# A change to a kernel

A Trainium2 kernel in raw Bass. Each change is traced through the code before it is run; then its result is given, and at the end why.

## The inputs

The reference program's inputs, by name, type and shape:

~~~text
L0_attn_x: float32 [4, 512, 512]
L0_attn_wq_a: float32 [128, 512]
L0_attn_q_a_ln_w: float32 [128]
L0_attn_wq_b: float32 [4096, 128]
L0_attn_wkv_a: float32 [96, 512]
L0_attn_kv_a_ln_w: float32 [32]
L0_attn_wkv_b: float32 [6144, 32]
L0_attn_wo: float32 [512, 4096]
L0_ffn_w_gate: float32 [1376, 512]
L0_ffn_w_up: float32 [1376, 512]
L0_ffn_w_down: float32 [512, 1376]
L0_c: float32 [4, 512]
L0_wmod: float32 [512, 3072]
~~~

## The kernel

This version passes the check below. Parts that the changes do not touch are left out, as marked.

~~~python
from contextlib import ExitStack
import concourse.bass as bass
from concourse import mybir
F32 = mybir.dt.float32
F32R = mybir.dt.float32r
I32 = mybir.dt.int32
BF16 = mybir.dt.bfloat16
ALU = mybir.AluOpType
ACT = mybir.ActivationFunctionType
AX = mybir.AxisListType
P = 128
B, S, D = 4, 512, 512
H, NOPE, ROPE, VD, KVR, QR = 32, 64, 64, 128, 32, 128
HALF = ROPE // 2
I = 1376
TC = S // P
KC = D // P
IC = (I + P - 1) // P
HG = 4
G = H // HG
QD = KVR + ROPE
QW = HG * QD
QA = QR + KVR + ROPE
TRI = P * TC * (TC + 1) // 2
ONE = 1
NEG = -3.0e38
EPS_LN, EPS_RMS, EPS_BIT = 1e-5, 1e-6, 1e-5
MSCALE = 0.1 * 4.852030263919617 + 1.0
SCALE = (NOPE + ROPE) ** -0.5 * MSCALE * MSCALE
SC_ORDER = [3, 2, 0, 1]
SC_BANK = {3: (0, 0), 2: (1, 0), 0: (1, 384), 1: (0, 0)}
P_OFF = {3: 0, 2: 512, 0: 896, 1: 1024}
T_OFF = {0: 0, 1: 512, 3: 896, 2: 1024}
ACT_COLS = 1024
DVE_AFTER = {1: (0, 1), 2: (2, 3), 5: (4,), 6: (5,)}
ROW_BANK = (4, 5, 0, 1)
def rows_of(ic):
    return min(P, I - ic * P)
def adaln_block(nc, x, wa, wqn, wkn, wqp, wv, wo, wg, wu, wd, qln, kvln, cT, wmod, cos, sin2, out, mod_dram):
    top = [(nc.sbuf_base + 31) // 32 * 32]
    def place(name, shape, dt=F32, at=None):
        size = 2 if dt is BF16 else 4
        for n in shape[1:]:
            size *= n
        off = top[0] if at is None else at
        t = nc.alloc_sbuf_tensor_at(name, list(shape), dt, offset=off)
        end = (off + size + 31) // 32 * 32
        assert end <= nc.sbuf_usable_end, name
        if at is None:
            top[0] = end
        return t, end
    ident, _ = place("ident", (P, P))
# ... lines 53 to 57 left out
    below, _ = place("below", (P, 2, KC * I // 4), at=e)
    g_sb, _ = place("g_sb", (P, G, D))
# ... lines 60 to 63 left out
    gate_raw, _ = place("gate_raw", (P, KC, I), at=top[0])
    gate_w, _ = place("gate_w", (P, KC, I), F32R)
    up_raw, _ = place("up_raw", (P, KC, I), at=top[0])
    up_w, _ = place("up_w", (P, KC, I), F32R)
    down_raw, _ = place("down_raw", (P, IC, D), at=top[0])
    down_w, _ = place("down_w", (P, IC, D), F32R)
    bit, _ = place("bit", (P, 32))
# ... lines 71 to 73 left out
    ut_sb, _ = place("ut_sb", (P, TC, 2 * D))
    wkn_t, _ = place("wkn_t", (NOPE, H, KVR), at=top[0])
    ga_sb, _ = place("ga_sb", (P, D))
# ... lines 77 to 89 left out
    rb, e = place("rb", (P, 2, TC, HG, KVR), at=e)
    pr, e = place("pr", (P, 2, TRI), at=e)
    pts, e = place("pts", (P, HG, TRI), at=e)
    rsb, e = place("rsb", (P, S), at=e)
    qs, e = place("qs", (P, 2, TC, HG, QD), at=e)
    stat, e = place("stat", (P, 64), at=e)
    wo_g, e = place("wo_g", (P, HG, D), at=e)
    wv_g, e = place("wv_g", (P, HG, KVR), at=e)
    below_p, e = place("below_p", (P, 2, IC * D // H), BF16, at=e)
    xn, e = place("xn", (P, TC, D), at=shared)
    h2, e = place("h2", (P, KC, S), at=e)
    xn_a, hT = xn, h2
    stage, _ = place("stage", (P, 2, KC, 2 * D), at=e)
    h2_hi, e = place("h2_hi", (P, KC, S), F32R, at=e)
    h2_lo, e = place("h2_lo", (P, KC, S), F32R, at=e)
# ... lines 105 to 115 left out
    ps = ctx.enter_context(nc.psum_tensor("ps", [P, 8, 512], F32))
    def sem(name):
        return ctx.enter_context(nc.semaphore(name))
# ... lines 119 to 137 left out
    g_done = sem("g_done")
    below_done = sem("below_done")
    tern_done = sem("tern_done")
    su_sum = sem("su_sum")
    su_sumps = sem("su_sumps")
    su_bit = sem("su_bit")
    su_tern = sem("su_tern")
# ... lines 145 to 172 left out
    qg_abs = sem("qg_abs")
    qg_rot = sem("qg_rot")
    qs_done = sem("qs_done")
    q_tr = sem("q_tr")
    qh_done = sem("qh_done")
    ql_done = sem("ql_done")
    s_done = sem("s_done")
    s_red = sem("s_red")
# ... lines 181 to 184 left out
    pts_dve = sem("pts_dve")
    rs_done = sem("rs_done")
    rb_done = sem("rb_done")
    av_done = sem("av_done")
    r_done = sem("r_done")
    rsb_done = sem("rsb_done")
    ut_done = sem("ut_done")
# ... lines 192 to 204 left out
    def alone(eng):
        eng.sem_inc(waits_passed, 1)
    x_v = x.rearrange("b (t p) d -> b p t d", p=P)
    out_v = out.rearrange("b (t p) d -> b p t d", p=P)
    N_CHAIN_A, N_CHAIN_C = 50, 48
# ... lines 210 to 223 left out
    def linker(eng, chain, base):
        n = [0]
        def link(ins):
            n[0] += 1
            ins.then_inc(chain, 1)
        def linked():
            eng.wait_ge(chain, base + n[0])
        return n, link, linked
    def pe_rows(pe, bb, half, pair):
        pe.wait_ge(xa_done, (bb + 1) * TC)
        for k in range(2 * half, 2 * half + 2):
            for t in range(TC):
                m = pe.transpose(ps[:, pair + k % 2, t * P:(t + 1) * P], xn_a[:, t, k * P:(k + 1) * P], ident[:])
            m.then_inc(tra_done, 1)
    def pe_latents(pe, bb, pair):
        pe.wait_ge(hT_done, (bb + 1) * KC)
        for t in range(TC):
            for k in range(KC):
                m = pe.matmul(ps[:, pair + t // 2, (t % 2) * 256:(t % 2) * 256 + QA], hT[:, k, t * P:(t + 1) * P],
                              wa_sb[:, k, :], start=(k == 0), stop=(k == KC - 1))
        m.then_inc(qa_ps, 1)
    def pe_latents_t(pe, bb, pair):
        pe.wait_ge(tok_done, (bb + 1) * 2)
        for t in range(TC):
            m = pe.transpose(ps[:, pair, t * P:(t + 1) * P], qtok[:, t, :], ident[:])
        m.then_inc(lat_tr, 1)
        for t in range(TC):
            m = pe.transpose(ps[0:QD, pair + 1, t * P:(t + 1) * P], kt_sb[:, t, :], ident[:])
        m.then_inc(lat_tr, 1)
    def act_rows(act, bb, half, pair):
        if half == 0:
            act.wait_ge(moda_done, bb + 1)
        for k in range(2 * half, 2 * half + 2):
            act.wait_ge(tra_done, bb * KC + k + 1)
            act.activation(hT[:, k, :], ps[:, pair + k % 2, :], ACT.Identity, bias=mod_a[:, 0, k:k + 1],
                           scale=mod_a[:, 1, k:k + 1]).then_inc(hT_done, 1)
    def act_latents(act, bb, pair):
        act.wait_ge(qa_ps, bb + 1)
        act.activation(qa_sb[:].rearrange("p (a t) n -> p a t n", a=2),
                       ps[:, pair:pair + 2, :].rearrange("p a (t n) -> p a t n", t=2)[:, :, :, 0:QA],
                       ACT.Copy).then_inc(qa_done, 1)
    def act_latents_t(act, bb, pair):
        act.wait_ge(lat_tr, bb * 2 + 1)
        act.activation(qnT[:], ps[:, pair, :], ACT.Copy, scale=qln_sb[:, 0:1]).then_inc(qnT_done, 1)
        act.wait_ge(lat_tr, bb * 2 + 2)
        act.activation(k_hi[0:QD, :], ps[0:QD, pair + 1, :], ACT.Copy).then_inc(kh_done, 1)
    def dve_projections(dve, bb):
        n, link, linked = linker(dve, chain_a, bb * N_CHAIN_A)
        mv = small_a[:, 24:32].rearrange("p (t e) -> p t e", e=2)
        def modulation():
            dve.tensor_copy(mod_a[:], mod_all[:, 0:2, :, bb]).then_inc(moda_done, 1)
        def statistics():
            dve.wait_ge(x_in, (bb + 1) * 16)
            for t in range(TC):
                link(dve.bn_stats(small_a[:, 6 * t:6 * t + 6], x_sb[:, t, :]))
        def root():
            linked()
            alone(dve)
            for t in range(TC):
                link(dve.bn_aggr(small_a[:, 24 + 2 * t:26 + 2 * t], small_a[:, 6 * t:6 * t + 6]))
            linked()
            rsqrt(dve, link, linked, small_a[:, 32:36], mv[:, :, 1], small_a[:, 64:68], small_a[:, 72:76], EPS_LN)
        def rows():
            for t in range(TC):
                dve.tensor_scalar(xn_a[:, t, :], x_sb[:, t, :], small_a[:, 24 + 2 * t:25 + 2 * t],
                                  small_a[:, 32 + t:33 + t], ALU.subtract, ALU.mult).then_inc(xa_done, 1)
        def norms():
            dve.wait_ge(qa_done, bb + 1)
            for t in range(TC):
                link(dve.tensor_tensor_reduce(scr[:, t, :], qa_sb[:, t, 0:QR], qa_sb[:, t, 0:QR], 1.0 / QR, 0.0,
                                              ALU.mult, ALU.add, small_a[:, 40 + t:41 + t]))
                link(dve.tensor_tensor_reduce(krot[:, 0, t, 0, :], qa_sb[:, t, QR:QR + KVR],
                                              qa_sb[:, t, QR:QR + KVR], 1.0 / KVR, 0.0,
                                              ALU.mult, ALU.add, small_a[:, 44 + t:45 + t]))
            linked()
            rsqrt(dve, link, linked, small_a[:, 48:56], small_a[:, 40:48], small_a[:, 64:72], small_a[:, 72:80],
                  EPS_RMS)
        def latents():
            for t in range(TC):
                link(dve.tensor_scalar(qtok[:, t, :], qa_sb[:, t, 0:QR], small_a[:, 48 + t:49 + t], None, ALU.mult))
                link(dve.scalar_tensor_tensor(kt_sb[:, t, 0:KVR], qa_sb[:, t, QR:QR + KVR],
                                              small_a[:, 52 + t:53 + t], kvln_sb[:], ALU.mult, ALU.mult))
            xk = qa_sb[:, :, QR + KVR:QA].rearrange("p t (e j) -> p t e j", e=2)
            link(dve.tensor_tensor(krot[:, 0], xk, cos_sb[:].unsqueeze(2).broadcast_to((P, TC, 2, HALF)), ALU.mult))
            link(dve.tensor_tensor(krot[:, 1], xk, sin_sb[:], ALU.mult))
            linked()
            dve.tensor_tensor(kt_sb[:, :, KVR:KVR + HALF], krot[:, 0, :, 0], krot[:, 1, :, 1],
                              ALU.add).then_inc(tok_done, 1)
            dve.tensor_tensor(kt_sb[:, :, KVR + HALF:QD], krot[:, 0, :, 1], krot[:, 1, :, 0],
                              ALU.add).then_inc(tok_done, 1)
            assert n[0] == N_CHAIN_A, n[0]
        return [modulation, statistics, root, rows, norms, latents]
    def dve_key_low(dve, bb, pair):
        dve.wait_ge(kh_done, bb + 1)
        dve.tensor_tensor(k_lo[0:QD, :], ps[0:QD, pair + 1, :], k_hi[0:QD, :].bitcast(F32),
                          ALU.subtract).then_inc(kl_done, 1)
    with nc.Block() as block:
# ... lines 321 to 353 left out
        def _(pool):
            pool.memset(ident[:], 0.0).then_inc(su_id, 1)
            pool.memset(ones[:], 1.0).then_inc(su_id, 1)
            pool.memset(mask[:], 0.0).then_inc(su_id, 1)
            pool.memset(down_raw[:, IC - 1, :], 0.0).then_inc(su_pad, 1)
            pool.wait_ge(su_id, 3)
            pool.affine_select(out=ident[:], in_=ident[:], compare_op=ALU.not_equal, fill=1.0, base=0,
                               pattern=[[-1, P]], channel_multiplier=1).then_inc(su_id, 1)
            pool.affine_select(out=mask[:], in_=mask[:], compare_op=ALU.is_ge, fill=NEG, base=S - P,
                               pattern=[[-1, S]], channel_multiplier=1).then_inc(su_id, 1)
# ... lines 364 to 367 left out
            def sums(n, raw, need):
                act.wait_ge(su_w[n], need)
                flat = raw[:].rearrange("p a b -> p (a b)")
                q = flat.shape[1] // 4
                for i in range(4):
                    if 4 * n + i >= 1:
                        act.wait_ge(su_sum, 4 * n + i)
                    act.activation(junk[:].bitcast(BF16)[:, 0:q], flat[:, i * q:(i + 1) * q], ACT.Abs,
                                   accum_out=bit[:, 4 * n + i:4 * n + i + 1]).then_inc(su_sum, 1)
            def queries(i):
                act.wait_ge(su_wqps, i + 1)
                act.activation(wq_sb[:].rearrange("p (g a n) -> p g a n", g=G, a=3)[:, 4 * i:4 * i + 4, 0, :],
                               ps[:, 3 - i, :].rearrange("p (g n) -> p g n", g=4), ACT.Copy).then_inc(su_wqsb, 1)
# ... lines 381 to 391 left out
        def _(pe):
            def modulation(i):
                pe.wait_ge(su_stage[i % 2], 16 * (i // 2 + 1))
                for n in range(2):
                    if 2 * i + n >= 2:
                        pe.wait_ge(su_modsb, 2 * i + n - 1)
                    for k in range(KC):
                        m = pe.matmul(ps[0:B, n, :], cs_t[:, k * B:(k + 1) * B], stage[:, i % 2, k, n * D:(n + 1) * D],
                                      start=(k == 0), stop=(k == KC - 1))
                    m.then_inc(su_modps, 1)
            def weight_sum(n):
                pe.wait_ge(su_sum, 4 * n + 4)
                pe.matmul(ps[:, 0, n * 4:n * 4 + 4], ones[:], bit[:, 4 * n:4 * n + 4], start=True,
                          stop=True).then_inc(su_sumps, 1)
# ... lines 406 to 418 left out
            def queries(i):
                for h in range(i * H // 4, (i + 1) * H // 4):
                    m = pe.matmul(ps[:, 3 - h // 16, (h % 16) * KVR:(h % 16 + 1) * KVR], wqn_t[:, h, :],
                                  wkn_t[:, h, :], start=True, stop=True)
                if i % 2 == 1:
                    m.then_inc(su_wqps, 1)
# ... lines 425 to 434 left out
            for n in (1, 2):
                pe.wait_ge(su_bit, 5 * n - 4)
                weight_sum(n)
        @block.vector
        def _(dve):
            dve.wait_ge(su_exp, 1)
            dve.tensor_scalar(ce_t, ce_t, 1.0, None, ALU.add).then_inc(su_silu, 1)
            dve.wait_ge(su_silu, 1)
            dve.reciprocal(cs_t, ce_t).then_inc(su_silu, 1)
            dve.wait_ge(su_silu, 2)
            dve.tensor_tensor(cs_t, cs_t, c_t, ALU.mult).then_inc(su_silu, 1)
            def modulation(i):
                dve.wait_ge(su_modps, i + 1)
                dve.tensor_copy(mrow[:, i, :], ps[0:B, i % 2, :]).then_inc(su_modsb, 1)
            def thresholds(n):
                dve.wait_ge(su_sumps, n + 1)
                dve.tensor_reduce(bit[:, 12 + n:13 + n], ps[:, 0, n * 4:n * 4 + 4], AX.X, ALU.add).then_inc(su_bit, 1)
                dve.wait_ge(su_bit, n * 5 + 1)
                dve.tensor_scalar(bit[:, 15 + n:16 + n], bit[:, 12 + n:13 + n], 1.0 / (I * D), None,
                                  ALU.mult).then_inc(su_bit, 1)
                dve.wait_ge(su_bit, n * 5 + 2)
                dve.tensor_scalar(bit[:, 18 + n:19 + n], bit[:, 15 + n:16 + n], EPS_BIT, 0.5, ALU.add,
                                  ALU.mult).then_inc(su_bit, 1)
                if n == 0:
                    dve.tensor_copy(bit[:, 24:25], bit[:, 15:16]).then_inc(su_bit, 1)
                else:
                    dve.tensor_tensor(bit[:, 24 + n:25 + n], bit[:, 23 + n:24 + n], bit[:, 15 + n:16 + n],
                                      ALU.mult).then_inc(su_bit, 1)
                dve.wait_ge(su_bit, n * 5 + 3)
                dve.tensor_scalar(bit[:, 21 + n:22 + n], bit[:, 18 + n:19 + n], -1.0, None, ALU.mult).then_inc(su_bit, 1)
            def ternary_gate():
                rf, wf = (a[:].rearrange("p a b -> p (a b)") for a in (gate_raw, gate_w))
                q = rf.shape[1] // 4
                for i in range(4):
                    sl = slice(i * q, (i + 1) * q)
                    if i >= 2:
                        dve.wait_ge(su_tern, 2 * i - 2)
                    dve.tensor_scalar(below[:, i % 2, :], rf[:, sl], bit[:, 21:22], None, ALU.is_lt).then_inc(su_tern, 1)
                    dve.wait_ge(su_tern, 2 * i + 1)
                    dve.scalar_tensor_tensor(wf[:, sl], rf[:, sl], bit[:, 18:19], below[:, i % 2, :],
                                             ALU.is_gt, ALU.subtract).then_inc(su_tern, 1)
            shifts, statistics, root, rows, norms, latents = dve_projections(dve, 0)
            statistics()
            root()
            rows()
            for i in range(6):
# ... lines 481 to 484 left out
            scales = mod_all[:].rearrange("p (e f) k b -> p e f (k b)", f=2)[:, :, 1, :]
            dve.tensor_scalar(scales, scales, 1.0, None, ALU.add).then_inc(su_modall, 1)
            dve.wait_ge(su_modall, 2)
            shifts()
            gates = mrow[:].rearrange("b (e f) n -> b e f n", e=2)[:, :, 2, :]
            size = mrow[:].rearrange("b (e f) n -> b e f n", e=2)[:, :, 0, :]
            dve.scalar_tensor_tensor(size, gates, -1.0, gates, ALU.mult, ALU.max).then_inc(su_gate, 1)
            dve.wait_ge(su_gate, 1)
            dve.tensor_scalar(gates, gates, 0.0, 2.0, ALU.is_ge, ALU.mult).then_inc(su_gate, 1)
            dve.wait_ge(su_gate, 2)
            dve.tensor_scalar(gates, gates, -1.0, None, ALU.add).then_inc(su_gate, 1)
            dve.wait_ge(su_gate, 3)
            dve.scalar_tensor_tensor(gates, size, 0.25, gates, ALU.max, ALU.mult).then_inc(su_gate, 1)
            thresholds(0)
            dve.wait_ge(su_bit, 5)
            ternary_gate()
            norms()
            dve.wait_ge(su_const, 64)
            latents()
            dve_key_low(dve, 0, 6)
            thresholds(1)
            thresholds(2)
            dve.wait_ge(su_bit, 15)
            dve.wait_ge(su_tern, 8)
    def low(eng, b, t):
        eng.wait_ge(h2hi_done, b * TC + t + 1)
        cols = slice(t * P, (t + 1) * P)
        eng.tensor_tensor(h2_lo[:, :, cols], h2[:, :, cols], h2_hi[:, :, cols].bitcast(F32),
                          ALU.subtract).then_inc(h2lo_done, 1)
    def steps(eng, b, step):
        with eng.Fori(0, H // 8 - 1) as it:
            for j in range(8):
                step(b * H + it * 8, b * G + it * 2, it * 2, j, False)
        it = H // 8 - 1
        for j in range(8):
            step(b * H + it * 8, b * G + it * 2, it * 2, j, True)
    def batches(eng, batch):
        batch(0, True, True)
        with eng.Fori(1, B - 1) as b:
            batch(b, True, False)
        batch(B - 1, False, False)
    START = [("Q", 0), ("Q", 1), ("Q", 2), ("X", 0), ("Q", 3), ("S", 0)]
    def ffn_order(with_next):
        if not with_next:
            return [("F", ic) for ic in range(IC)]
        return [("F", 0), ("F", 1), ("F", 2), ("F", 3), ("R", 0), ("R", 1), ("F", 4), ("L", 0), ("F", 5), ("F", 6),
                ("F", 7), ("T", 0), ("F", 8), ("Q", 0), ("Q", 1), ("F", 9), ("X", 0), ("Q", 2), ("F", 10), ("Q", 3),
                ("S", 0)]
    def parts_of(i):
        return range(2 * i, min(2 * i + 2, 7))
    with nc.Block() as block:
        @block.sync
        def _(sp):
            def batch(b, with_next, first):
                if first:
                    with sp.Fori(0, G) as g:
                        sp.wait_ge(gw_used, ONE + g)
                        alone(sp)
                        sp.dma_start(wo_g[:], wo[:, bass.ds(g * HG, HG), :]).then_inc(gw_in, 16)
                        sp.dma_start(wv_g[:], wv[:, bass.ds(g * HG, HG), :]).then_inc(gw_in, 16)
                if with_next:
# ... lines 546 to 559 left out
            def rotate(pb, p, G_par, tc, first):
                pool.wait_ge(qg_rot, ONE + (pb + p + 1) * 2)
                if not first:
                    pool.wait_ge(q_tr, ONE + pb + 4 * (p // 4 - 1))
                r = rot[:, p % 2]
                o = qs[:, G_par, tc]
                pool.tensor_tensor(o[:, :, KVR:KVR + HALF], r[:, 0, 0], r[:, 1, 1], ALU.add).then_inc(qs_done, 1)
                pool.tensor_tensor(o[:, :, KVR + HALF:QD], r[:, 0, 1], r[:, 1, 0], ALU.add).then_inc(qs_done, 1)
            def batch(b, with_next, first):
                def step(ub, gb, gl, j, last):
                    pool.wait_ge(rs_done, ub + j + 1)
                    alone(pool)
                    pool.tensor_copy(rb[:, j // 4, :, j % 4, :],
                                     stat[:, 32 + 4 * (j % 4):36 + 4 * (j % 4)].unsqueeze(2).broadcast_to((P, TC, KVR))
                                     ).then_inc(rb_done, 1)
                    p = j + 7
                    if not (last and p >= 8):
                        rotate(ub, p, (p // 4) % 2, p % 4, False)
# ... lines 578 to 591 left out
        def _(act):
            def q_abs(ub, p, first, bank=7):
                act.wait_ge(qg_rot, ONE + (ub + p + 1) * 2)
                if not first:
                    act.wait_ge(q_tr, ONE + ub + 4 * (p // 4 - 1))
                act.activation(qs[:, (p // 4) % 2, p % 4, :, 0:KVR],
                               ps[:, bank, 0:HG * KVR].rearrange("p (h c) -> p h c", h=HG), ACT.Copy).then_inc(qg_abs, 1)
            def q_high(ub, v, bank=5):
                act.wait_ge(q_tr, ONE + ub + v + 1)
                if v >= 1:
                    act.wait_ge(s_done, ONE + (ub + v - 1) * 4)
                act.activation(q_hi[0:QD, v % 2, :], ps[0:QD, bank, :], ACT.Copy).then_inc(qh_done, 1)
            def exps(ub, x_):
                act.wait_ge(negm, ub + x_ + 1)
                for i, qc in enumerate(SC_ORDER):
                    n = (qc + 1) * P
                    pp = pr[:, x_ % 2, P_OFF[qc]:P_OFF[qc] + n]
                    m = act.activation(pp, pp, ACT.Exp, bias=stat[:, 8 + 4 * (x_ % 2) + qc:9 + 4 * (x_ % 2) + qc],
                                       scale=SCALE, accum_out=stat[:, 16 + 4 * (x_ % 4) + qc:17 + 4 * (x_ % 4) + qc])
                m.then_inc(p_done, 1)
            def batch(b, with_next, first):
                exps(b * H, 0)
                q_high(b * H, 2)
                def step(ub, gb, gl, j, last):
                    g = j // 4
                    if not (last and j + 1 >= 8):
                        exps(ub, j + 1)
                    act.wait_ge(pt_done, ub + j + 1)
                    act.wait_ge(av_done, ONE + gb + g)
                    act.activation(pts[:, j % 4, 0:ACT_COLS],
                                   ps[:, 2:5, :].rearrange("p a n -> p (a n)")[:, 0:ACT_COLS],
                                   ACT.Copy).then_inc(pts_act, 1)
                    if not (last and j + 3 >= 8):
                        q_high(ub, j + 3)
                    if first and j % 4 == 1:
                        act.wait_ge(gw_used, ONE + gb + g + 1)
                        act.activation(g_sb[:, bass.ds(gl + g, 1), :], ps[:, 6:7, :], ACT.Copy).then_inc(g_done, 1)
                    if j % 4 == 3:
                        act.wait_ge(r_done, gb + g + 1)
                        act.activation(rsb[:], ps[:, 6, :], ACT.Copy).then_inc(rsb_done, 1)
                    if not (last and j + 7 >= 8):
                        q_abs(ub, j + 7, False)
                steps(act, b, step)
                act.wait_ge(modc_done, b + 1)
                for t in range(TC):
                    act.wait_ge(trc_done, b * TC + t + 1)
# ... lines 638 to 642 left out
                    act.wait_ge(h2_done, b * TC + t + 1)
                    act.activation(h2_hi[:, :, cols], h2[:, :, cols], ACT.Copy).then_inc(h2hi_done, 1)
                for n, (kind, ic) in enumerate(ffn_order(with_next)):
                    pair = 4 + 2 * (n % 2)
# ... lines 647 to 649 left out
                    M = rows_of(ic)
                    act.wait_ge(gate_ps, b * IC + ic + 1)
                    if ic >= 2:
                        act.wait_ge(in_done, ONE + b * IC + ic - 1)
                    act.activation(gcopy[0:M, ic % 2, :], ps[0:M, pair, :], ACT.Copy).then_inc(gc_done, 1)
                    act.wait_ge(in_done, ONE + b * IC + ic + 1)
                    if ic >= 2:
                        act.wait_ge(dn_used, b * (IC - 1) + ic - 1)
                    act.activation(i_hi[0:M, ic % 2, :], inter[0:M, ic % 2, :], ACT.Copy).then_inc(ihi_done, 1)
            def piece(bb, kind, i, pair):
                if kind == "R":
# ... lines 661 to 675 left out
        def _(pe):
            def q_gen(ub, p, gl, bank=None):
                if bank is None:
                    bank = 7
                    pe.wait_ge(qg_abs, ONE + ub + p)
                    pe.wait_ge(qg_rot, ONE + (ub + p) * 2)
                tc = p % 4
                w = wq_sb[:, bass.ds((gl + p // 4) * QW, QW)]
                pe.matmul(ps[:, bank, 0:QW], qnT[:, tc * P:(tc + 1) * P], w, start=True,
                          stop=True).then_inc(qg_done, 1)
            def q_transpose(ub, v, bank=None):
                pe.wait_ge(qs_done, (ub + 4 * (v // 4) + 4) * 2)
                pe.wait_ge(qg_abs, ONE + ub + 4 * (v // 4) + 4)
                if bank is None:
                    bank = 5
                    pe.wait_ge(qh_done, ONE + ub + v)
                    pe.wait_ge(ql_done, ONE + ub + v)
                for tc in range(TC):
                    m = pe.transpose(ps[0:QD, bank, tc * P:(tc + 1) * P], qs[:, (v // 4) % 2, tc, v % 4, :], ident[:])
                m.then_inc(q_tr, 1)
            def scores(ub, w, chunks, base=0, again=True):
                if 3 in chunks:
                    pe.wait_ge(qh_done, ONE + ub + w + 1)
                    pe.wait_ge(ql_done, ONE + ub + w + 1)
                    if base == 0:
                        pe.wait_ge(s_red, ONE + (ub + w) * 4)
                elif again:
                    pe.wait_ge(s_red, ONE + (ub + w) * 4 + 1)
                for qc in chunks:
                    bank, off = SC_BANK[qc]
                    n = (qc + 1) * P
                    o = ps[:, base + bank, off:off + n]
                    q = slice(qc * P, (qc + 1) * P)
                    pe.matmul(o, q_hi[0:QD, w % 2, q], k_hi[0:QD, 0:n], start=True, stop=False)
                    pe.matmul(o, q_hi[0:QD, w % 2, q], k_lo[0:QD, 0:n], start=False, stop=False)
                    pe.matmul(o, q_lo[0:QD, w % 2, q], k_hi[0:QD, 0:n], start=False, stop=True).then_inc(s_done, 1)
# ... lines 712 to 730 left out
            def free(bb, kind, i):
                if kind == "F":
                    pe.wait_ge(in_done, ONE + (bb - 1) * IC + i + 1)
                elif kind == "R":
                    pe.wait_ge(hT_done, bb * KC + 2 * i + 2)
# ... lines 736 to 740 left out
                elif kind == "Q":
                    pe.wait_ge(qg_abs, ONE + bb * H + parts_of(i)[-1] + 1)
                elif kind == "X":
                    pe.wait_ge(qh_done, ONE + bb * H + 2)
                    pe.wait_ge(ql_done, ONE + bb * H + 2)
            def batch(b, with_next, first):
                scores(b * H, 0, SC_ORDER[3:], 4)
                pe.wait_ge(in_done, ONE + b * IC)
                pe.wait_ge(qg_abs, ONE + b * H + 7)
                scores(b * H, 1, SC_ORDER[:3], 6)
                pe.wait_ge(s_red, ONE + (b * H + 1) * 4)
                q_transpose(b * H, 2)
                if not first:
                    pe.wait_ge(yp_done, ONE + (b - 1) * TC + 1)
                scores(b * H, 1, SC_ORDER[3:], 0, False)
                pe.wait_ge(yp_done, ONE + b * TC)
                alone(pe)
                def out_rows(t, gs):
                    for g in gs:
                        m = pe.matmul(ps[:, t, :], ut_sb[:, t, g * P:(g + 1) * P], g_sb[:, g, :],
                                      start=(g == 0), stop=(g == G - 1))
                    if G - 1 in gs:
                        m.then_inc(op_done, 1)
                def step(ub, gb, gl, j, last):
                    g = j // 4
                    pe.wait_ge(p_done, ub + j + 1)
                    pe.wait_ge(pts_act, ONE + ub + j)
                    pe.wait_ge(pts_dve, ONE + ub + j)
                    for kc in range(TC):
                        for qc in range(kc, TC):
# ... lines 771 to 774 left out
                    if not (last and j + 7 >= 8):
                        if j == 0:
                            pe.wait_ge(s_red, ONE + (ub + 2) * 4)
                        q_gen(ub, j + 7, gl)
                    if not (last and j + 2 >= 8):
                        scores(ub, j + 2, SC_ORDER[:3])
                    if not (last and j + 3 >= 8):
                        q_transpose(ub, j + 3)
                    if first and j % 4 == 1:
                        pe.wait_ge(gw_in, (gb + g + 1) * 32)
                        pe.wait_ge(ut_done, ONE + gb + g)
                        for h in range(HG):
                            m = pe.matmul(ps[h * KVR:(h + 1) * KVR, 6, :], wv_g[:, h, :], wo_g[:, h, :],
                                          start=True, stop=True)
                        m.then_inc(gw_used, 1)
                    if j % 4 == 3:
                        if first:
                            pe.wait_ge(g_done, ONE + gb + g + 1)
                        pe.wait_ge(rb_done, ub + j + 1)
                        pe.wait_ge(ut_done, ONE + gb + g)
                        for qc in range(TC):
                            m = pe.transpose(ps[:, 6, qc * P:(qc + 1) * P],
                                             rb[:, g, qc].rearrange("p h c -> p (h c)"), ident[:])
                        m.then_inc(r_done, 1)
                    if not (last and j + 2 >= 8):
                        scores(ub, j + 2, SC_ORDER[3:])
                    if last and j == 6:
                        pe.wait_ge(s_red, ONE + (ub + H // 4) * 4)
                        pe.wait_ge(g_done, ONE + G)
                        pe.wait_ge(ut_done, ONE + gb + 1)
                        out_rows(0, range(G - 1))
                    if last and j == 7:
                        out_rows(1, range(G - 1))
                    if j % 4 == 3:
                        pe.wait_ge(pts_act, ONE + ub + j + 1)
                        pe.wait_ge(pts_dve, ONE + ub + j + 1)
                        pe.wait_ge(rsb_done, ONE + gb + g + 1)
                        for kc in range(TC):
                            for h in range(HG):
# ... lines 814 to 817 left out
                steps(pe, b, step)
                def rows_t(t):
                    pe.wait_ge(xc_done, b * TC + t + 1)
                    for k in range(KC):
                        m = pe.transpose(ps[:, ROW_BANK[t], k * P:(k + 1) * P], xn[:, t, k * P:(k + 1) * P], ident[:])
                    m.then_inc(trc_done, 1)
                out_rows(2, range(2))
                pe.wait_ge(ut_done, ONE + (b + 1) * G)
                out_rows(0, [G - 1])
                out_rows(1, [G - 1])
                out_rows(2, range(2, G))
                out_rows(3, range(G // 2))
                rows_t(0)
                rows_t(1)
                out_rows(3, range(G // 2, G))
                rows_t(2)
                def gate_up(ic, pair, cols):
                    M = rows_of(ic)
                    for w, bank, s_ in ((gate_w, pair, gate_ps), (up_w, pair + 1, up_ps)):
                        for k in range(KC):
                            for i, a in enumerate((h2_hi, h2_lo)):
                                m = pe.matmul(ps[0:M, bank, cols], w[:, k, ic * P:ic * P + M], a[:, k, cols],
                                              start=(k == 0 and i == 0), stop=(k == KC - 1 and i == 1))
                        if cols.stop == S:
                            m.then_inc(s_, 1)
                pe.wait_ge(tern_done, ONE + 2 * H)
                pe.wait_ge(h2hi_done, b * TC + 2)
                pe.wait_ge(h2lo_done, b * TC + 2)
                gate_up(0, 4, slice(0, S // 2))
                gate_up(1, 6, slice(0, S // 2))
                rows_t(3)
                pe.wait_ge(h2hi_done, (b + 1) * TC)
                pe.wait_ge(h2lo_done, (b + 1) * TC)
                def down(ic):
                    M = rows_of(ic)
                    pe.wait_ge(ihi_done, b * IC + ic + 1)
                    pe.wait_ge(ilo_done, b * IC + ic + 1)
                    for t in range(TC):
                        for n, w in enumerate((i_hi, i_lo)):
                            m = pe.matmul(ps[:, t, :], w[0:M, ic % 2, t * P:(t + 1) * P], down_w[0:M, ic, :],
                                          start=(ic == 0 and n == 0), stop=(ic == IC - 1 and n == 1))
                        if ic == IC - 1:
                            m.then_inc(dn_done, 1)
                    if ic < IC - 1:
                        m.then_inc(dn_used, 1)
# ... lines 863 to 884 left out
        def _(dve):
            def q_rot(ub, p, bank=7):
                dve.wait_ge(qg_done, ub + p + 1)
                if p >= 2:
                    dve.wait_ge(qs_done, (ub + p - 1) * 2)
                xq = ps[:, bank, HG * KVR:QW].rearrange("p (e h j) -> p e h j", e=2, h=HG)
                tc = p % 4
                dve.tensor_tensor(rot[:, p % 2, 0], xq,
                                  cos_sb[:, tc, :].unsqueeze(1).unsqueeze(1).broadcast_to((P, 2, HG, HALF)),
                                  ALU.mult).then_inc(qg_rot, 1)
                dve.tensor_tensor(rot[:, p % 2, 1], xq,
                                  sin_sb[:, tc].unsqueeze(2).broadcast_to((P, 2, HG, HALF)),
                                  ALU.mult).then_inc(qg_rot, 1)
            def q_low(ub, v, bank=5):
                dve.wait_ge(qh_done, ONE + ub + v + 1)
                dve.tensor_tensor(q_lo[0:QD, v % 2, :], ps[0:QD, bank, :], q_hi[0:QD, v % 2, :].bitcast(F32),
                                  ALU.subtract).then_inc(ql_done, 1)
            def maxes(ub, w, base=0, last_at=None):
                if w >= 2:
                    dve.wait_ge(pt_done, ub + w - 1)
                for i, qc in enumerate(SC_ORDER):
# ... lines 906 to 913 left out
                    dve.tensor_tensor_reduce(pr[:, w % 2, P_OFF[qc]:P_OFF[qc] + n], ps[:, bank, off:off + n],
                                             mask[:, S - n:S], 1.0, NEG, ALU.add, ALU.max,
                                             stat[:, 4 * (w % 2) + qc:4 * (w % 2) + qc + 1]).then_inc(s_red, 1)
                dve.wait_ge(s_red, ONE + (ub + w + 1) * 4)
                if w >= 2:
                    dve.wait_ge(p_done, ub + w - 1)
                dve.tensor_scalar(stat[:, 8 + 4 * (w % 2):12 + 4 * (w % 2)], stat[:, 4 * (w % 2):4 + 4 * (w % 2)],
                                  -SCALE, None, ALU.mult).then_inc(negm, 1)
            def batch(b, with_next, first):
                maxes(b * H, 1, 6, (0, 0))
                q_low(b * H, 2)
                def step(ub, gb, gl, j, last):
                    g = j // 4
                    dve.wait_ge(pt_done, ub + j + 1)
                    dve.wait_ge(av_done, ONE + gb + g)
                    dve.tensor_copy(pts[:, j % 4, ACT_COLS:TRI], ps[:, 4, 0:TRI - ACT_COLS]).then_inc(pts_dve, 1)
                    dve.reciprocal(stat[:, 32 + 4 * (j % 4):36 + 4 * (j % 4)],
                                   stat[:, 16 + 4 * (j % 4):20 + 4 * (j % 4)]).then_inc(rs_done, 1)
                    if not (last and j + 7 >= 8):
                        q_rot(ub, j + 7)
                    if not (last and j + 2 >= 8):
                        maxes(ub, j + 2)
                    if not (last and j + 3 >= 8):
                        q_low(ub, j + 3)
                    if j % 4 == 3:
                        dve.wait_ge(y_out, ONE + b * (16 * TC))
                        dve.wait_ge(av_done, ONE + gb + g + 1)
                        dve.wait_ge(rsb_done, ONE + gb + g + 1)
                        dve.tensor_tensor(ut_sb[:, :, bass.ds((gl + g) * P, P)],
                                          ps[:, 6, :].rearrange("p (t n) -> p t n", t=TC),
                                          rsb[:].rearrange("p (t n) -> p t n", t=TC), ALU.mult).then_inc(ut_done, 1)
                    if first:
                        u = ub + j
                        dve.wait_ge(tern_done, ONE + u * 2)
                        parts = []
                        for n, raw, w in ((1, up_raw, up_w), (2, down_raw, down_w)):
                            q = raw[:].shape[1] * raw[:].shape[2] // H
                            parts.append((n, q) + tuple(a[:].rearrange("p a b -> p (a b)")[:, bass.ds(u * q, q)]
                                                        for a in (raw, w)))
                        for n, q, raw, w in parts:
                            dve.tensor_scalar(below_p[:, n - 1, 0:q], raw, bit[:, 21 + n:22 + n], None,
                                              ALU.is_lt).then_inc(below_done, 1)
                        for n, q, raw, w in parts:
                            dve.wait_ge(below_done, ONE + u * 2 + n)
                            dve.scalar_tensor_tensor(w, raw, bit[:, 18 + n:19 + n], below_p[:, n - 1, 0:q], ALU.is_gt,
                                                     ALU.subtract).then_inc(tern_done, 1)
                steps(dve, b, step)
                n_c, link, linked = linker(dve, chain_c, b * N_CHAIN_C)
                dve.tensor_copy(mod_c[:], mod_all[:, 2:4, :, b]).then_inc(modc_done, 1)
                dve.wait_ge(ga_in, (b + 1) * 16)
                for ts in ((0, 1), (2,), (3,)):
                    w = len(ts)
                    for t in ts:
                        dve.wait_ge(op_done, b * TC + t + 1)
                        link(dve.tensor_tensor(ut_sb[:, t, 0:D], ps[:, t, :], ga_sb[:], ALU.mult))
                    linked()
                    for t in ts:
                        dve.tensor_tensor(ut_sb[:, t, 0:D], ut_sb[:, t, 0:D], x_sb[:, t, :],
                                          ALU.add).then_inc(x2_done, 1)
                    for i, t in enumerate(ts):
                        dve.wait_ge(x2_done, ONE + b * TC + t + 1)
# ... lines 975 to 983 left out
                    for i, t in enumerate(ts):
                        dve.tensor_scalar(xn[:, t, :], ut_sb[:, t, 0:D], small_c[:, 12 + 2 * i:13 + 2 * i],
                                          small_c[:, 16 + i:17 + i], ALU.subtract, ALU.mult).then_inc(xc_done, 1)
                dve.wait_ge(h2lo_done, b * TC + 3)
                low(dve, b, 3)
                pieces = dve_projections(dve, b + 1) if with_next else []
                for n, (kind, ic) in enumerate(ffn_order(with_next)):
# ... lines 991 to 996 left out
                    M = rows_of(ic)
                    dve.wait_ge(gc_done, b * IC + ic + 1)
                    dve.wait_ge(up_ps, b * IC + ic + 1)
                    if ic >= 2:
                        dve.wait_ge(ihi_done, b * IC + ic - 1)
                        dve.wait_ge(ilo_done, b * IC + ic - 1)
                    dve.tensor_tensor(inter[0:M, ic % 2, :], ps[0:M, pair + 1, :], gcopy[0:M, ic % 2, :],
                                      ALU.mult).then_inc(in_done, 1)
# ... lines 1005 to 1020 left out
            def piece(bb, kind, i, pair):
                if kind == "T":
                    dve_key_low(dve, bb, pair)
                elif kind == "Q":
                    for p in parts_of(i):
                        q_rot(bb * H, p, pair + p % 2)
                elif kind == "X":
                    for v in range(2):
                        q_low(bb * H, v, pair + v)
                elif kind == "S":
                    maxes(bb * H, 0, pair)
# ... lines 1032 to 1039 left out
    def corr_dim(r):
        return ROPE * math.log(orig / (r * 2 * math.pi)) / (2 * math.log(base))
    low = max(math.floor(corr_dim(32.0)), 0)
    high = min(math.ceil(corr_dim(1.0)), ROPE - 1)
    hi = high + 0.001 if low == high else float(high)
# ... lines 1045 to 1051 left out
def kernel(L0_attn_x, L0_attn_wq_a, L0_attn_q_a_ln_w, L0_attn_wq_b, L0_attn_wkv_a, L0_attn_kv_a_ln_w, L0_attn_wkv_b,
# ... lines 1053 to 1082 left out
    aps = {n: nc.dram_tensor(n, a.shape, F32, kind="ExternalInput").ap() for n, a in arrays.items()}
    out = nc.dram_tensor("out", (B, S, D), F32, kind="ExternalOutput").ap()
    mod_dram = nc.dram_tensor("mod_dram", (B, 6 * D), F32, kind="Internal").ap()
# ... lines 1086 to 1089 left out
~~~

## The check

Each version is built for the chip and then run in the instruction-level simulator with its race detector on. The run must end, and the outputs must be finite and agree with the reference within bounds. A version can fail by a data race, a semaphore race, a deadlock, NaN or inf, wrong values, a read of memory that it has not written, or a refusal by the build. The simulator fills memory that was never written with NaN and refuses most reads of bytes that still belong to an earlier tile.

## Change 1, to the kernel above

~~~diff
--- before.py
+++ after.py
@@ -31,9 +31,12 @@
 SC_BANK = {3: (0, 0), 2: (1, 0), 0: (1, 384), 1: (0, 0)}
 P_OFF = {3: 0, 2: 512, 0: 896, 1: 1024}
 T_OFF = {0: 0, 1: 512, 3: 896, 2: 1024}
-ACT_COLS = 1024
+PTS_COLS = {("act", False): (S, TRI), ("dve", False): (0, S), ("act", True): (0, 2 * S), ("dve", True): (2 * S, TRI)}
 DVE_AFTER = {1: (0, 1), 2: (2, 3), 5: (4,), 6: (5,)}
-ROW_BANK = (4, 5, 0, 1)
+OUT_AT = {1: [(0, [0])], 2: [(0, [1])], 3: [(0, [2])], 4: [(0, [3, 4])], 5: [(0, [5]), (1, [0, 1])],
+          6: [(0, [6]), (1, [2, 3, 4])], 7: [(1, [5, 6]), (2, [0, 1, 2, 3])]}
+OUT_BANK = (7, 5, 0, 1)
+ROW_BANK = (4, 5, 2, 3)
 def rows_of(ic):
     return min(P, I - ic * P)
 def adaln_block(nc, x, wa, wqn, wkn, wqp, wv, wo, wg, wu, wd, qln, kvln, cT, wmod, cos, sin2, out, mod_dram):
@@ -618,17 +621,17 @@
                         exps(ub, j + 1)
                     act.wait_ge(pt_done, ub + j + 1)
                     act.wait_ge(av_done, ONE + gb + g)
-                    act.activation(pts[:, j % 4, 0:ACT_COLS],
-                                   ps[:, 2:5, :].rearrange("p a n -> p (a n)")[:, 0:ACT_COLS],
+                    lo, hi = PTS_COLS["act", first]
+                    act.activation(pts[:, j % 4, lo:hi], ps[:, 2:5, :].rearrange("p a n -> p (a n)")[:, lo:hi],
                                    ACT.Copy).then_inc(pts_act, 1)
+                    if j % 4 == 3:
+                        act.wait_ge(r_done, gb + g + 1)
+                        act.activation(rsb[:], ps[:, 6, :], ACT.Copy).then_inc(rsb_done, 1)
                     if not (last and j + 3 >= 8):
                         q_high(ub, j + 3)
                     if first and j % 4 == 1:
                         act.wait_ge(gw_used, ONE + gb + g + 1)
                         act.activation(g_sb[:, bass.ds(gl + g, 1), :], ps[:, 6:7, :], ACT.Copy).then_inc(g_done, 1)
-                    if j % 4 == 3:
-                        act.wait_ge(r_done, gb + g + 1)
-                        act.activation(rsb[:], ps[:, 6, :], ACT.Copy).then_inc(rsb_done, 1)
                     if not (last and j + 7 >= 8):
                         q_abs(ub, j + 7, False)
                 steps(act, b, step)
@@ -757,7 +760,7 @@
                 alone(pe)
                 def out_rows(t, gs):
                     for g in gs:
-                        m = pe.matmul(ps[:, t, :], ut_sb[:, t, g * P:(g + 1) * P], g_sb[:, g, :],
+                        m = pe.matmul(ps[:, OUT_BANK[t], :], ut_sb[:, t, g * P:(g + 1) * P], g_sb[:, g, :],
                                       start=(g == 0), stop=(g == G - 1))
                     if G - 1 in gs:
                         m.then_inc(op_done, 1)
@@ -778,6 +781,15 @@
                         q_gen(ub, j + 7, gl)
                     if not (last and j + 2 >= 8):
                         scores(ub, j + 2, SC_ORDER[:3])
+                    if j % 4 == 3:
+                        if first:
+                            pe.wait_ge(g_done, ONE + gb + g + 1)
+                        pe.wait_ge(rb_done, ub + j + 1)
+                        pe.wait_ge(ut_done, ONE + gb + g)
+                        for qc in range(TC):
+                            m = pe.transpose(ps[:, 6, qc * P:(qc + 1) * P],
+                                             rb[:, g, qc].rearrange("p h c -> p (h c)"), ident[:])
+                        m.then_inc(r_done, 1)
                     if not (last and j + 3 >= 8):
                         q_transpose(ub, j + 3)
                     if first and j % 4 == 1:
@@ -787,24 +799,22 @@
                             m = pe.matmul(ps[h * KVR:(h + 1) * KVR, 6, :], wv_g[:, h, :], wo_g[:, h, :],
                                           start=True, stop=True)
                         m.then_inc(gw_used, 1)
-                    if j % 4 == 3:
-                        if first:
-                            pe.wait_ge(g_done, ONE + gb + g + 1)
-                        pe.wait_ge(rb_done, ub + j + 1)
-                        pe.wait_ge(ut_done, ONE + gb + g)
-                        for qc in range(TC):
-                            m = pe.transpose(ps[:, 6, qc * P:(qc + 1) * P],
-                                             rb[:, g, qc].rearrange("p h c -> p (h c)"), ident[:])
-                        m.then_inc(r_done, 1)
                     if not (last and j + 2 >= 8):
                         scores(ub, j + 2, SC_ORDER[3:])
-                    if last and j == 6:
-                        pe.wait_ge(s_red, ONE + (ub + H // 4) * 4)
+                    if last and j == 1:
+                        pe.wait_ge(qg_abs, ONE + ub + 8)
+                        pe.wait_ge(qg_rot, ONE + (ub + 8) * 2)
                         pe.wait_ge(g_done, ONE + G)
+                        pe.wait_ge(ut_done, ONE + gb)
+                    if last and j == 5:
+                        pe.wait_ge(qh_done, ONE + ub + 8)
+                        pe.wait_ge(ql_done, ONE + ub + 8)
                         pe.wait_ge(ut_done, ONE + gb + 1)
-                        out_rows(0, range(G - 1))
                     if last and j == 7:
-                        out_rows(1, range(G - 1))
+                        pe.wait_ge(s_red, ONE + (ub + 8) * 4)
+                    if last:
+                        for t, gs in OUT_AT.get(j, ()):
+                            out_rows(t, gs)
                     if j % 4 == 3:
                         pe.wait_ge(pts_act, ONE + ub + j + 1)
                         pe.wait_ge(pts_dve, ONE + ub + j + 1)
@@ -821,11 +831,10 @@
                     for k in range(KC):
                         m = pe.transpose(ps[:, ROW_BANK[t], k * P:(k + 1) * P], xn[:, t, k * P:(k + 1) * P], ident[:])
                     m.then_inc(trc_done, 1)
-                out_rows(2, range(2))
                 pe.wait_ge(ut_done, ONE + (b + 1) * G)
                 out_rows(0, [G - 1])
                 out_rows(1, [G - 1])
-                out_rows(2, range(2, G))
+                out_rows(2, range(4, G))
                 out_rows(3, range(G // 2))
                 rows_t(0)
                 rows_t(1)
@@ -926,7 +935,9 @@
                     g = j // 4
                     dve.wait_ge(pt_done, ub + j + 1)
                     dve.wait_ge(av_done, ONE + gb + g)
-                    dve.tensor_copy(pts[:, j % 4, ACT_COLS:TRI], ps[:, 4, 0:TRI - ACT_COLS]).then_inc(pts_dve, 1)
+                    lo, hi = PTS_COLS["dve", first]
+                    dve.tensor_copy(pts[:, j % 4, lo:hi],
+                                    ps[:, 2:5, :].rearrange("p a n -> p (a n)")[:, lo:hi]).then_inc(pts_dve, 1)
                     dve.reciprocal(stat[:, 32 + 4 * (j % 4):36 + 4 * (j % 4)],
                                    stat[:, 16 + 4 * (j % 4):20 + 4 * (j % 4)]).then_inc(rs_done, 1)
                     if not (last and j + 7 >= 8):
@@ -965,7 +976,7 @@
                     w = len(ts)
                     for t in ts:
                         dve.wait_ge(op_done, b * TC + t + 1)
-                        link(dve.tensor_tensor(ut_sb[:, t, 0:D], ps[:, t, :], ga_sb[:], ALU.mult))
+                        link(dve.tensor_tensor(ut_sb[:, t, 0:D], ps[:, OUT_BANK[t], :], ga_sb[:], ALU.mult))
                     linked()
                     for t in ts:
                         dve.tensor_tensor(ut_sb[:, t, 0:D], ut_sb[:, t, 0:D], x_sb[:, t, :],
~~~

### Trace

1. The hunks, in the diff's order:
 - Constants: `ACT_COLS` becomes `PTS_COLS`, keyed by engine and `first`. New tables are `OUT_AT` and `OUT_BANK = (7, 5, 0, 1)`. `ROW_BANK` becomes (4, 5, 2, 3).
 - ACT step: the `pts` copy takes its columns from the table, and the `rsb` copy (bank 6, `r_done`, `rsb_done`) moves ahead of `q_high`.
 - PE `out_rows`: output bank `OUT_BANK[t]`.
 - PE step: the `rb` transposes (bank 6, `r_done`) move before `q_transpose`.
 - PE step: new waits at last j = 1, 5, 7, with `out_rows` spread over j = 1..7. `g_done` and `ut_done` waits move from j = 6 to j = 1 and 5.
 - PE tail: `out_rows(2, range(2))` removed, and `range(2, G)` becomes `range(4, G)`.
 - DVE: table columns for the `pts` copy, and `OUT_BANK[t]` for the output read.

2. `PTS_COLS`. TRI = 128*4*5/2 = 1280. With first True, ACT takes 0..1023 and DVE takes 1024..1279, as before. With first False, ACT takes 512..1279 (banks 3, 4) and DVE takes 0..511 (bank 2). The halves meet without a gap, and the engines sit in different banks. PSUM reads by both engines are legal. Both copies wait on `pt_done` and `av_done`, and PE waits on both `pts_act` and `pts_dve`.

3. The moved `rb` transposes at j = 3. Could PE wait on something that now comes later? `rb_done` ≥ ub+4 comes from Pool after `rs_done`, which DVE raises right after its `pts` copy, needing only `pt_done` of this step. `g_done` ≥ ONE+gb+g+1 is raised by ACT at j = 1 of the same group. `ut_done` ≥ ONE+gb+g belongs to the previous group. All three precede.

4. The moved `rsb` copy. ACT waits `r_done` ≥ gb+g+1, which PE now raises before `q_transpose(ub, j + 3)`. ACT then runs `q_high`, which needs that `q_tr`. Neither engine holds the other. Overwriting `rsb` is covered: PE waited `ut_done` ONE+gb+g, the previous reader, before the transposes that raise `r_done`.

5. Bank 7 for t = 0 from last j = 1. `q_gen(ub, j + 7, gl)` runs in the last octet only at j = 0, with p = 7. Its readers are covered by `qg_abs` ≥ ONE+ub+8 and `qg_rot` ≥ ONE+(ub+8)*2, and nothing else opens bank 7 before g = 7. So no other group's start clears the accumulation bits there, which the Trainium skill's PSUM page says a first matmul does for a whole bank in its quadrants.

6. Bank 5 for t = 1 from j = 5. The last `q_transpose` is at j = 4, v = 7. `qh_done` and `ql_done` ≥ ONE+ub+8 cover both readers. Bank 0 for t = 2 at j = 7: the last scores are at j = 5, w = 7, and `s_red` ≥ ONE+(ub+8)*4 covers their reads.

7. Which groups do these matmuls read? For t = 0 the table gives 0; 1; 2; 3,4; 5; 6 at j = 1..6, and the tail adds 7. For t = 1: 0,1; 2,3,4; 5,6; then 7. For t = 2: 0..3, then 4..7. Each g appears once. At j = 1, gb = b*8+6, so `ut_done` ≥ ONE+gb covers groups 0..5. At j = 5 the wait ONE+gb+1 covers group 6.

8. Now the other wait at j = 1: `pe.wait_ge(g_done, ONE + G)`, with G = 32//4 = 8, so 9. Who raises `g_done`? ACT alone in the printed lines: `if first and j % 4 == 1:` then `act.wait_ge(gw_used, ONE + gb + g + 1)` and the copy with `then_inc(g_done, 1)`. That is one per group, at j = 1 and j = 5 of each octet.
 Counts in batch 0: the base is ONE, since PE waits for ONE+gb+g+1 at j = 3 after one increment per group. Octet 0 gives 2 and 3, octet 1 gives 4 and 5, octet 2 gives 6 and 7. In the last octet (it = 3, gb = 6), j = 1 gives 8. The ninth comes at j = 5.

9. Could the base be higher, so that 9 is reached at j = 1? Then the passing kernel's wait at j = 3 would be met before the current ACT copy out of bank 6, so it would not guard that copy. The passing count therefore likely puts the base at 1. The line where it is set is not printed.

10. Can ACT reach j = 5's increment while PE stands at j = 1? It needs `gw_used` ≥ ONE+6+1+1 = 9. PE raises that in `if first and j % 4 == 1:` at j = 5, after the `wv_g`/`wo_g` matmuls, later in its own program. ACT is held even sooner: at j = 2 it needs `pt_done` ≥ ub+3 from PE's next steps. PE waits for ACT and ACT waits for PE.

11. Does `first` guard the new wait? `if last and j == 1:` has no such guard, and `batch(0, True, True)` runs the last octet with `last` True. The old wait stood at j = 6, after j = 5's group 7 matmuls, so the same count was reachable. Later batches would find it met, but batch 0 never ends.

12. Remaining places. `rows_t(2)` and `rows_t(3)` in banks 2 and 3 follow PE's `pts_act` and `pts_dve` waits at j = 7. `rows_t(1)` reuses bank 5 after `xc_done` ≥ b*TC+2, past DVE's read of t = 1. `gate_up(1, 6, ...)` writes bank 7 after t = 0 was read. `down` reuses banks 0..3 only after `ihi_done`, which follows DVE's reads. ACT's reader of `ROW_BANK` is partly left out.

13. Weighing: bank reuse and accumulation close. The `g_done` wait of 9 at last j = 1 in batch 0, when only 8 can be reached, stops PE on every schedule, before any output exists. No earlier race appeared in the octets before it. The forecast is a deadlock.

Verdict before the run: it deadlocks (chance of passing: 3 in 100).

### Result

The version deadlocked.

~~~text
DeadlockException: Deadlock detected!
simulate(): machine quiescent with 5 timeline(s) still parked — deadlock:
  Core 0: ACT waits for PE, PE waits for ACT.
  The program has branches, so an instruction said to be still to come may never run.
  Core 0: ACT is stuck at I-1650 (EventSemaphore, just before kernel.py:625): pt_done (Sem167) is 26 and must be >= 27. PE I-3580 (Matmult, kernel.py:775) would add 1, but comes 12 instructions after I-3566, where PE is stuck; 37 more instructions would add to it.
  Core 0: PE is stuck at I-3566 (EventSemaphore, just before kernel.py:763): g_done (Sem122) is 8 and must be >= 9. ACT I-1688 (Activation, kernel.py:634) would add 1, but comes 27 instructions after I-1650, where ACT is stuck.
  Core 0: SP is stuck at I-571 (EventSemaphore, just before kernel.py:551): x2_done (Sem137) is 1 and must be >= 5. DVE I-7857 (TensorTensor, kernel.py:982) would add 1, but comes 105 instructions after I-7715, where DVE is stuck; 11 more instructions would add to it.
  Core 0: DVE is stuck at I-7715 (EventSemaphore, just before kernel.py:939): pt_done (Sem167) is 26 and must be >= 27. PE I-3580 (Matmult, kernel.py:775) would add 1, but comes 12 instructions after I-3566, where PE is stuck; 37 more instructions would add to it.
  Core 0: PL is stuck at I-834 (EventSemaphore, just before kernel.py:575): rs_done (Sem170) is 26 and must be >= 27. DVE I-7717 (Reciprocal, kernel.py:941) would add 1, but comes 2 instructions after I-7715, where DVE is stuck; 37 more instructions would add to it.
~~~

## Trying a fix

Steps 8 and 10 found this fault. The message agrees: `g_done` is 8 of 9, and ACT I-1688 follows I-1650, parked on `pt_done` 26 of 27. Through last j = 6 only groups 0..6 are read, so a count of ONE + G - 1 suffices.

~~~diff
--- before.py
+++ after.py
@@ -805,5 +805,5 @@
                         pe.wait_ge(qg_abs, ONE + ub + 8)
                         pe.wait_ge(qg_rot, ONE + (ub + 8) * 2)
-                        pe.wait_ge(g_done, ONE + G)
+                        pe.wait_ge(g_done, ONE + G - 1)
                         pe.wait_ge(ut_done, ONE + gb)
                     if last and j == 5:
~~~

The new count is 8, which ACT raises at last j = 1 after group 6's matmuls, already behind PE. It covers every `g_sb` group read through j = 6. In batch 0 the existing wait at j = 7 needs 9 and covers group 7 before the tail. The ninth increment follows a `gw_used` from PE at j = 5, so it cannot race. The remaining risk is a bank or left-out reader fault that the deadlock hid. Chance of passing: 90 in 100.

The patched version passed the check.

The pass confirms that a count of 8 is reachable at last j = 1 and that the deadlock hid no second fault that this check finds. The patched version was not run on a chip. The patch cures the fault and keeps the whole change. Group 0 alone is read at j = 1, so waiting for group 6's copy there is earlier than its first read at j = 6 requires.

## Why change 1 failed

A wait may ask only for a count whose increments do not depend on later instructions of the waiting engine. The rule comes from the code's counts, and the message confirms it. Before the change the wait stood at j = 6, after PE's own matmuls for group 7. A chip would hang too (not run): the Trainium skill's page "Debugging Trainium Hangs" lists unsatisfiable semaphore waits as a cause.

The trace in hindsight. The forecast was right. Steps 8 and 10 decided it, and they hold. Step 10 also named ACT's park at `pt_done` ≥ ub+3, which is 27 with ub = 24. Step 9 inferred the base of 1 from the passing kernel's count, since the line that sets it is not printed, and the value 8 in the message settles it. The message does not test the bank reuse of steps 5, 6 and 12, since PE stopped before its first `out_rows`. The patched version leaves those banks as the change put them and passes the simulator, but a simulator pass settles nothing about the chip. ACT's reader of `ROW_BANK` was partly left out.

To carry over. When a semaphore wait moves earlier in a loop, recount what its producer can have reached at the new place on every trip that runs the wait, the first batch included, and check whether the missing increment depends on later instructions of the waiting engine. Here a wait for all eight groups moved from j = 6 to j = 1, ahead of group 7's matmuls at j = 5.
